# A change to a kernel

A Trainium2 kernel in Tile for eight cores. Each change is traced through the code before it is run; then its result is given, and at the end why.

## The inputs

From the reference program:

~~~python
kernel_name = 'mk_xattn_ffn_d2_seqx_r8_5a8808'
~~~

The reference program's inputs, by name, type and shape, before any split over the cores:

~~~text
x: bfloat16 [32, 128, 128]
ctx_1024: bfloat16 [32, 128, 128]
L0_xattn_W_q: bfloat16 [128, 128]
L0_xattn_W_k: bfloat16 [128, 128]
L0_xattn_W_v: bfloat16 [128, 128]
L0_xattn_W_o: bfloat16 [128, 128]
L0_ffn_norm_w: bfloat16 [128]
L0_ffn_wq: bfloat16 [128, 2048]
L0_ffn_keys: bfloat16 [8, 32, 2, 128]
L0_ffn_expert_down: bfloat16 [1024, 128]
L0_ffn_expert_up: bfloat16 [1024, 128]
L1_xattn_Wq: bfloat16 [128, 128]
L1_xattn_bq: bfloat16 [128]
L1_xattn_Wk: bfloat16 [128, 128]
L1_xattn_bk: bfloat16 [128]
L1_xattn_Wv: bfloat16 [128, 128]
L1_xattn_bv: bfloat16 [128]
L1_xattn_Wo: bfloat16 [128, 128]
L1_xattn_bo: bfloat16 [128]
L1_ffn_rhs: bfloat16 [128, 128]
~~~

## The kernel

This version passes the check below.

~~~python
import numpy as np
from ml_dtypes import bfloat16
import concourse.tile as tile
from concourse import bass, mybir
DT = mybir.dt
BF, FP, HF = DT.bfloat16, DT.float32, DT.float16
ALU = mybir.AluOpType
AF = mybir.ActivationFunctionType
AX = mybir.AxisListType.X
PSUM = bass.MemoryType.PSUM
NB = 4
STRIDE = (1, 2, 4, 8)
NK = (128, 64, 32, 16)
KOFF = (0, 128, 192, 224)
POFF = (0, 0, 64, 96)
RS8 = 1.0 / float(np.sqrt(8.0))
MAGIC = 12582912.0
BLOCK = object()
class Op:
    __slots__ = ("eng", "name", "fn", "args", "kw")
    def __init__(self, eng, name, fn, args, kw):
        self.eng, self.name, self.fn, self.args, self.kw = eng, name, fn, args, kw
class Alloc:
    __slots__ = ("tag", "make", "uses")
    def __init__(self, tag, make, uses):
        self.tag, self.make, self.uses = tag, make, uses
class Eng:
    def __init__(self, tag, real):
        self._tag, self._real = tag, real
    def __getattr__(self, name):
        fn = getattr(self._real, name)
        return lambda *a, **k: Op(self._tag, name, fn, a, k)
def _box(ap):
    dims = ap.ap
    ps = dims[0][0]
    p0, f0 = divmod(ap.offset, ps) if ps else (0, ap.offset)
    f1 = f0 + sum(st * (n - 1) for st, n in dims[1:])
    return p0, p0 + dims[0][1] - 1, f0, f1
def _cols(ap):
    n = 1
    for _, k in ap.ap[1:]:
        n *= k
    return n
class Streams:
    LAT = {"PE": 195, "ACT": 100, "DVE": 100, "POOL": 110}
    def __init__(self, avail, slots):
        self.free = {"PE": 0, "ACT": 1500, "DVE": 200, "POOL": 200}
        self.acc = {}
        self.avail = avail
        self.slots = slots
        self.owner = {}
        self.warm = False
        self.now = 0
    def aps(self, op):
        ws, rs = [], []
        first = True
        for k, a in list(enumerate(op.args)) + list(op.kw.items()):
            if hasattr(a, "dep_tracking_offset"):
                (ws if first else rs).append(a)
                first = False
        return ws, rs
    def dur(self, op, w, rs):
        n = _cols(w) if w is not None else 1
        psum = any(r.tensor.name in self.owner for r in rs)
        fp = w is not None and w.dtype == FP
        src = rs[0] if rs else None
        if op.eng == "PE":
            c = 0.52 if self.warm else 0.834
            n = _cols(rs[1]) if op.name == "matmul" else 128
            f = 1.0
            if src.dtype == FP:
                f = 4.0 if op.name == "matmul" else 2.0
            if op.name == "matmul" and src.ap[0][1] == 32:
                f = 0.55
            return max(27, n * c * f)
        if op.name == "preload_act_table_set":
            return 1283
        nin = max([n] + [_cols(r) for r in rs[:2]])
        if op.eng == "ACT":
            return nin * 0.833 + (145 if len(rs) > 1 else 60)
        if op.eng == "POOL":
            if op.name in ("memset", "tensor_copy"):
                return nin * 0.7 + 50
            if op.name == "tensor_scalar":
                return nin * 1.2 + 50
            return nin * 1.95 + 70
        if op.name == "memset":
            return nin * 0.5 + 60
        if op.name in ("max", "match_replace"):
            return _cols(rs[-1]) * 1.04 + 69
        if op.name == "scalar_tensor_tensor":
            return nin * 1.042 + 130
        if op.name == "tensor_scalar" and not psum:
            bf = w.dtype == BF and src.dtype == BF
            return nin * (0.27 if bf else 0.55) + 120
        if op.name == "tensor_copy" and w.dtype == BF:
            return nin * 0.52 + 66
        return nin * 1.042 + 69
    def ready(self, op):
        ws, rs = self.aps(op)
        t = 0
        for ap, wr in [(a, True) for a in ws] + [(a, False) for a in rs]:
            nm = ap.tensor.name
            b = _box(ap)
            t = max(t, self.avail.get(nm, 0))
            for ob, owr, end, eng in self.acc.get(nm, ()):
                if not (wr or owr):
                    continue
                if ob[1] < b[0] or b[1] < ob[0] or ob[3] < b[2] or b[3] < ob[2]:
                    continue
                if eng == op.eng:
                    lat = 0 if eng == "PE" else (130 if owr else 0)
                else:
                    lat = self.LAT[eng] + (70 if op.eng == "PE" else 0)
                t = max(t, end + lat)
        return max(t, self.free[op.eng])
    def done_at(self, tile):
        return max((a[2] for a in self.acc.get(tile.name, ()) if a[1]), default=0)
    def issue(self, op, start):
        ws, rs = self.aps(op)
        end = start + self.dur(op, ws[0] if ws else None, rs)
        self.free[op.eng] = end
        self.now = max(self.now, start)
        for ap, wr in [(a, True) for a in ws] + [(a, False) for a in rs]:
            nm = ap.tensor.name
            lst = self.acc.setdefault(nm, [])
            b = _box(ap)
            lst.append((b, wr, end, op.eng))
            if len(lst) > 64:
                del lst[0:16]
            own = self.owner.get(nm)
            if own and op.eng != "PE":
                own[1] -= 1
                if own[1] == 0:
                    self.slots[own[0]].append(end + 100)
        return op.fn(*op.args, **op.kw)
    def run(self, streams):
        live = [[pr, g, None, True, None] for pr, g in streams]
        while live:
            cands = []
            progress = False
            for st in list(live):
                if st[3]:
                    try:
                        st[2] = st[1].send(st[4])
                    except StopIteration:
                        live.remove(st)
                        progress = True
                        continue
                    st[4] = None
                    st[3] = False
                req = st[2]
                if req is BLOCK:
                    st[3] = True
                    continue
                if isinstance(req, Alloc):
                    sl = self.slots[req.tag]
                    if not sl:
                        continue
                    t = sl.pop(0)
                    tile = req.make()
                    self.owner[tile.name] = [req.tag, req.uses]
                    self.avail[tile.name] = t
                    st[3], st[4] = True, tile
                    progress = True
                    break
                t = self.ready(req)
                key = (t, st[0])
                cands.append((t, st[0], st, req.eng))
            else:
                if not cands:
                    if progress:
                        continue
                    assert not live, "streams are stuck"
                    return
                t, _, st, eng = min(cands, key=lambda c: c[0])
                t, _, st, eng = min((c for c in cands if c[3] == eng and c[0] <= t + 200), key=lambda c: c[1])
                st[4] = self.issue(st[2], t)
                st[3] = True
def input_shard_spec():
    return {
        "x": (("core_a", "core_b", "hbm"), None, None),
        "ctx_1024": (("core_a", "core_b", "hbm"), None, None),
    }
def _consts():
    i = np.arange(128)
    idm = np.eye(128, dtype=np.float32)
    sel = np.zeros((128, 1024), np.float32)
    e = np.arange(1024)
    for base in (0, 64):
        sel[base + e // 32, e] = 1.0
        sel[base + 32 + e % 32, e] = 1.0
    selA = np.zeros((128, 4, 128), np.float32)
    selB = np.zeros((128, 4, 128), np.float32)
    for g in range(4):
        selA[g, g, :] = 1.0
        for j in (1, 2, 3):
            selB[j * 4 + g, g, POFF[j]:POFF[j] + NK[j]] = 1.0
    row = np.zeros((128, 128), np.float32)
    row[0] = 1.0
    cb = np.concatenate(
        [idm, sel, selA.reshape(128, 512), selB.reshape(128, 512), row], 1
    ).astype(bfloat16)
    inv = 1.0 / 10000.0 ** (np.arange(0, 8, 2, dtype=np.float64) / 8.0)
    fr = np.outer(i, inv)
    c = np.repeat(np.cos(fr), 2, axis=1)
    s = np.repeat(np.sin(fr), 2, axis=1)
    s[:, 0::2] *= -1.0
    mask = np.zeros((128, 16), np.float32)
    mask[i, i // 8] = 1.0
    eps = np.zeros((128, 2), np.float32)
    eps[:, 0] = 1e-5
    eps[:, 1] = 1e-10
    cf = np.concatenate([idm, c, s, mask, eps, -c, -s], 1).astype(np.float32)
    return cb, cf
def kernel(tc, ins, outs):
    nc = tc.nc
    out = outs[0]
    V, S, G, T = Eng("DVE", nc.vector), Eng("ACT", nc.scalar), Eng("POOL", nc.gpsimd), Eng("PE", nc.tensor)
    cbn, cfn = _consts()
    cbd = nc.inline_tensor(cbn, name="k_cb")
    cfd = nc.inline_tensor(cfn, name="k_cf")
    from contextlib import ExitStack
    with ExitStack() as ctx:
        cp = ctx.enter_context(tc.tile_pool(name="const", bufs=1))
        wk = ctx.enter_context(tc.tile_pool(name="work", bufs=4))
        psP = ctx.enter_context(tc.tile_pool(name="psP", bufs=1, space=PSUM))
        pa = ExitStack()
        psA = pa.enter_context(tc.tile_pool(name="psA", bufs=1, space=PSUM))
        def bank(tag, dt=FP, uses=1):
            def make():
                pool = pools["B"] if tag in ("W0", "W1") else psA if tag == "X" else psP
                return pool.tile([128, 512 if dt == FP else 1024], dt, tag=tag, name=tag, bufs=BUFS.get(tag, 1))
            return Alloc(tag, make, uses)
        def tbank(dt=FP, uses=1):
            return bank("t", dt, uses)
        pools = {}
        BUFS = {"S": 3, "X": 2}
        nc.scalar.preload_act_table_set("natural_log_exp_and_others")
        x_sb = cp.tile([128, NB, 128], BF, name="x_sb")
        c_sb = cp.tile([128, NB, 128], BF, name="c_sb")
        cf = cp.tile([128, cfn.shape[1]], FP, name="cf")
        cb = cp.tile([128, cbn.shape[1]], BF, name="cb")
        w0 = cp.tile([128, 4, 128], BF, name="w0")
        w1 = cp.tile([128, 5, 128], BF, name="w1")
        wq = cp.tile([128, 2048], BF, name="wq")
        ky = cp.tile([128, 2, 2, 128], BF, name="ky")
        ed = cp.tile([128, 8, 128], BF, name="ed")
        eu = cp.tile([128, 8, 128], BF, name="eu")
        vecs = cp.tile([128, 5], BF, name="vecs")
        bo_pad = cp.tile([128, 128], BF, name="bo_pad")
        nc.sync.dma_start(out=x_sb[:], in_=ins["x"].rearrange("b t d -> t b d"))
        nc.scalar.dma_start(out=cb[:, 0:128], in_=cbd[:, 0:128])
        nc.scalar.dma_start(out=w0[:, 0, :], in_=ins["L0_xattn_W_q"][:, :])
        nc.sync.dma_start(out=c_sb[:], in_=ins["ctx_1024"].rearrange("b t d -> t b d"))
        nc.scalar.dma_start(out=cf[:], in_=cfd[:, :])
        for k, n in enumerate(("W_k", "W_v", "W_o")):
            nc.sync.dma_start(out=w0[:, k + 1, :], in_=ins["L0_xattn_" + n][:, :])
        nc.sync.dma_start(out=cb[:, 128:], in_=cbd[:, 128:])
        nc.sync.dma_start(out=wq[:], in_=ins["L0_ffn_wq"][:, :])
        nc.sync.dma_start(
            out=ky[:],
            in_=ins["L0_ffn_keys"].rearrange("(c h) k p j -> (h k) c p j", c=2),
        )
        nc.sync.dma_start(out=ed[:], in_=ins["L0_ffn_expert_down"].rearrange("(n p) d -> p n d", p=128))
        nc.sync.dma_start(out=eu[:], in_=ins["L0_ffn_expert_up"].rearrange("(n p) d -> p n d", p=128))
        for k, n in enumerate(("xattn_Wq", "xattn_Wk", "xattn_Wv", "xattn_Wo", "ffn_rhs")):
            nc.sync.dma_start(out=w1[:, k, :], in_=ins["L1_" + n][:, :])
        for k, n in enumerate(("L0_ffn_norm_w", "L1_xattn_bq", "L1_xattn_bk", "L1_xattn_bv")):
            nc.gpsimd.dma_start(out=vecs[:, k:k + 1], in_=ins[n].rearrange("(p o) -> p o", o=1))
        nc.gpsimd.memset(bo_pad[:], 0.0)
        nc.gpsimd.dma_start(out=bo_pad[0:1, :], in_=ins["L1_xattn_bo"].rearrange("(o p) -> o p", o=1))
        idb = cb[:, 0:128]
        sel = cb[:, 128:1152]
        selA = cb[:, 1152:1664].rearrange("p (g k) -> p g k", g=4)
        selB = cb[:, 1664:2176].rearrange("p (g k) -> p g k", g=4)
        onesrow = cb[:, 2176:2304]
        idf = cf[:, 0:128]
        ropeC = cf[:, 128:136]
        ropeS = cf[:, 136:144]
        hmask = cf[:, 144:160]
        eps5 = cf[:, 160:161]
        eps10 = cf[:, 161:162]
        nropeC = cf[:, 162:170]
        nropeS = cf[:, 170:178]
        lnexp, reload = [], []
        done = set()
        def after(later, earlier):
            tc.add_manual_dep(later.ins, earlier.ins.name,
                              mybir.DependencyInfo(mybir.DependencyClass.NoSync, mybir.DependencyReason.DATA),
                              reason="act table order")
        def ln_stats(src, tag):
            mv = wk.tile([128, NB, 2], FP, tag="mv" + tag, name="mv", bufs=1)
            for b in range(NB):
                st = wk.tile([128, 6], FP, tag="bnst", name="st", bufs=8)
                yield V.bn_stats(st[:], src[:, b, :])
                yield V.bn_aggr(mv[:, b, :], st[:])
            return mv
        def rsq(v, scale, bias, tag, bufs=4):
            r = wk.tile(list(v.shape), FP, tag="rs" + tag, name="r", bufs=bufs)
            i1 = yield S.activation(r[:], v, AF.Ln, bias=bias, scale=scale)
            if reload:
                after(i1, reload[-1])
            lnexp.append((yield S.activation(r[:], r[:], AF.Exp, scale=-0.5)))
            return r
        ones = cp.tile([128, 128], BF, name="ones")
        Kpad = cp.tile([128, NB, 16, 32], BF, name="Kpad")
        Qpad = cp.tile([128, NB, 16, 32], BF, name="Qpad")
        Vh = cp.tile([128, NB, 16, 9], HF, name="Vh")
        Vl = cp.tile([128, NB, 16, 9], HF, name="Vl")
        nw = cp.tile([128, 1], FP, name="nw")
        def fills():
            yield V.memset(ones[:], 1.0)
            for pad in (Qpad, Kpad):
                yield V.memset(pad[:].rearrange("p b h d -> p (b h) d")[:, :, 24:32], 0.0)
            yield V.memset(Kpad[:].rearrange("p b h d -> p (b h) d")[:, :, 24:25], 1.0)
            yield G.memset(Vh[:, :, :, 8:9], 1.0)
            yield G.memset(Vl[:, :, :, 8:9], 0.0)
            done.add("fill")
        xT = cp.tile([128, NB, 128], BF, name="xT")
        ctxT = cp.tile([128, NB, 128], BF, name="ctxT")
        wqT = cp.tile([128, 1, 128], BF, name="wqT")
        wkvT = cp.tile([128, 2, 128], BF, name="wkvT")
        woT = cp.tile([128, 1, 128], FP, name="woT")
        cs = cp.tile([128, 128], FP, name="cs")
        stats0 = {}
        def tcopy(eng, dst, src, n, ident, tag):
            p = yield bank(tag, BF)
            for k in range(n):
                yield T.transpose(p[:, k * 128:(k + 1) * 128], src(k), ident)
            yield eng(dst, p[:, 0:n * 128].rearrange("p (n t) -> p n t", n=n))
        def start_x():
            yield from tcopy(S.copy, xT[:], lambda k: x_sb[:, k, :], NB, idb, "t")
            yield from tcopy(S.copy, ctxT[:], lambda k: c_sb[:, k, :], NB, idb, "X")
            yield from tcopy(S.copy, woT[:], lambda k: w0[:, 3, :], 1, idb, "l0")
            done.add("x")
        def start_w():
            yield from tcopy(V.tensor_copy, wqT[:], lambda k: w0[:, 0, :], 1, idb, "X")
            p = yield bank("l1")
            yield T.matmul(p[:, 0:128], ones[:], wqT[:, 0, :], start=True, stop=True)
            yield S.copy(cs[:], p[:, 0:128])
            yield from tcopy(V.tensor_copy, wkvT[:], lambda k: w0[:, 1 + k, :], 2, idb, "l0")
            yield V.tensor_copy(nw[:], vecs[:, 0:1])
            done.add("w")
        def start_s():
            mv = yield from ln_stats(x_sb, "0")
            stats0["mv"] = mv
            stats0["r"] = yield from rsq(mv[:, :, 1], 1.0, eps5, "0", 1)
            done.add("s0")
        QTAG = ("t", "l1", "S", "S")
        def qkv(b0, nb=1):
            n = 16 * nb
            mv0, r0 = stats0["mv"], stats0["r"]
            pa_ = yield bank(QTAG[b0], FP, 6)
            pq, pk, pv = pa_[:, 0:128], pa_[:, 128:256], pa_[:, 256:384]
            for i in range(nb):
                yield T.matmul(pq[:, i * 128:(i + 1) * 128], xT[:, b0 + i, :], wqT[:, 0, :], start=True, stop=True)
            for i in range(nb):
                yield T.matmul(pk[:, i * 128:(i + 1) * 128], ctxT[:, b0 + i, :], wkvT[:, 0, :], start=True, stop=True)
            for i in range(nb):
                yield T.matmul(pv[:, i * 128:(i + 1) * 128], ctxT[:, b0 + i, :], wkvT[:, 1, :], start=True, stop=True)
            W_ = 128 * nb
            vh3 = Vh[:, b0:b0 + nb].rearrange("p b h d -> p (b h) d")[:, :, 0:8]
            vl3 = Vl[:, b0:b0 + nb].rearrange("p b h d -> p (b h) d")[:, :, 0:8]
            pv3 = pv[:, 0:W_].rearrange("p (n d) -> p n d", d=8)
            yield S.copy(vh3, pv3)
            u1 = wk.tile([128, n, 8], FP, tag="t1k", name="u1", bufs=2)
            u2 = wk.tile([128, n, 4, 2], FP, tag="t2k", name="u2", bufs=2)
            yield V.tensor_tensor(u1[:], pk[:, 0:W_].rearrange("p (n d) -> p n d", d=8),
                            ropeC.unsqueeze(1).to_broadcast([128, n, 8]), op=ALU.mult)
            sw = pk[:, 0:W_].rearrange("p (n k two) -> p n k two", k=4, two=2)
            sS = ropeS.rearrange("p (k two) -> p k two", two=2)
            for a in (0, 1):
                yield V.tensor_tensor(u2[:, :, :, a], sw[:, :, :, 1 - a],
                                sS[:, :, a].unsqueeze(1).to_broadcast([128, n, 4]), op=ALU.mult)
            fk = wk.tile([128, n, 8], FP, tag="ropef", name="f", bufs=4)
            yield G.tensor_tensor(fk[:], u1[:], u2[:].rearrange("p n k two -> p n (k two)"), op=ALU.add)
            t1 = wk.tile([128, nb, 16, 8], FP, tag="t1q", name="t1", bufs=2)
            t2 = wk.tile([128, nb, 16, 4, 2], FP, tag="t2q", name="t2", bufs=2)
            cC = nropeC.unsqueeze(1).to_broadcast([128, 16, 8])
            sS = nropeS.rearrange("p (k two) -> p k two", two=2)
            tt = []
            for i in range(nb):
                t = wk.tile([128, 16, 8], FP, tag="tq", name="t", bufs=4)
                yield V.scalar_tensor_tensor(t[:].rearrange("p h d -> p (h d)"), cs[:], mv0[:, b0 + i, 0:1],
                                       pq[:, i * 128:(i + 1) * 128], op0=ALU.mult, op1=ALU.subtract)
                tt.append(t)
            for i in range(nb):
                r = r0[:, b0 + i:b0 + i + 1]
                yield V.scalar_tensor_tensor(t1[:, i], tt[i][:], r, cC, op0=ALU.mult, op1=ALU.mult)
                sw = tt[i][:].rearrange("p h (k two) -> p h k two", two=2)
                for a in (0, 1):
                    yield V.scalar_tensor_tensor(t2[:, i, :, :, a], sw[:, :, :, 1 - a], r,
                                           sS[:, :, a].unsqueeze(1).to_broadcast([128, 16, 4]), op0=ALU.mult, op1=ALU.mult)
            fq = wk.tile([128, n, 8], FP, tag="ropef", name="f", bufs=4)
            yield (V if b0 < 2 else G).tensor_tensor(fq[:], t1[:].rearrange("p b h d -> p (b h) d"),
                                                t2[:].rearrange("p b h k two -> p (b h) (k two)"), op=ALU.add)
            for pad, f, lo in ((Kpad, fk, 8), (Qpad, fq, 16)):
                dst = pad[:, b0:b0 + nb].rearrange("p b h d -> p (b h) d")
                hi = dst[:, :, 0:16] if lo == 16 else dst[:, :, 0:32].rearrange("p n (a d) -> p n a d", a=2)[:, :, :, 0:8]
                if lo == 16:
                    hi = hi.rearrange("p n (a d) -> p n a d", a=2)
                yield S.copy(hi, f[:].unsqueeze(2).to_broadcast([128, n, 2, 8]))
                yield (V if b0 == 0 else G).tensor_tensor(dst[:, :, lo:lo + 8], f[:], dst[:, :, 0:8], op=ALU.subtract)
            yield V.tensor_tensor(vl3, pv3, vh3, op=ALU.subtract)
        x1 = cp.tile([128, NB, 128], FP, name="x1")
        ATAG = ("l0", "l1", "l0", "l1")
        STAG = ("X", "S", "X", "S")
        def attn0(b):
            tag = ATAG[b]
            ROWS = [slice(32 * j, 32 * j + 32) for j in range(4)]
            def tr(srcs, name):
                p = yield bank(tag, BF)
                for i, src in enumerate(srcs):
                    for g in range(4):
                        yield T.transpose(p[:, (4 * i + g) * 128:(4 * i + g + 1) * 128],
                                    src[:, b, 4 * g:4 * g + 4, :].rearrange("p h d -> p (h d)"), idb)
                n = 4 * len(srcs)
                dst = wk.tile([128, n, 128], BF, tag=name, name=name)
                yield S.copy(dst[:], p[:, 0:128 * n].rearrange("p (g t) -> p g t", g=n))
                return dst
            def scores(c, lhs, rhs):
                sc = []
                for a in (0, 1):
                    sc.append((yield bank(STAG[b])))
                for g in range(4):
                    for a in (0, 1):
                        r = ROWS[2 * c + a]
                        yield T.matmul(sc[a][:, g * 128:(g + 1) * 128], lhs[r, g, :], rhs[r, g, :], start=True, stop=True)
                return sc
            KQ = yield from tr((Kpad, Qpad), "KQ")
            KT, QT = KQ[:, 0:4, :], KQ[:, 4:8, :]
            qh = Qpad[:, b].rearrange("p (g j) d -> p j g d", j=4)
            for c in range(2):
                sc = yield from scores(c, QT, KT)
                for a in (0, 1):
                    yield V.tensor_reduce(qh[:, 2 * c + a, :, 24], sc[a][:].rearrange("p (g k) -> p g k", g=4), axis=AX, op=ALU.max, negate=True)
            QM = yield from tr((Qpad,), "QM")
            done.add("h%d" % b)
            Ps = []
            for c in range(2):
                sc = yield from scores(c, KT, QM)
                for a in (0, 1):
                    P = wk.tile([128, 4, 128], HF, tag="P0", name="P", bufs=12)
                    yield S.activation(P[:].rearrange("p g q -> p (g q)"), sc[a][:], AF.Exp, scale=RS8)
                    Ps.append(P)
            done.add("e%d" % b)
            po = yield bank(tag, FP, 2)
            po3 = po[:, 0:144].rearrange("p (h d) -> p h d", h=16)
            for j in range(4):
                for g in range(4):
                    h = 4 * g + j
                    yield T.matmul(po3[:, h, :], Ps[j][:, g, :], Vh[:, b, h, :], start=True, stop=False)
                    yield T.matmul(po3[:, h, :], Ps[j][:, g, :], Vl[:, b, h, :], start=False, stop=True)
            rin = wk.tile([128, 16], FP, tag="rin0", name="rin")
            yield V.reciprocal(rin[:], po3[:, :, 8])
            o = wk.tile([128, 16, 8], FP, tag="o", name="o")
            yield V.tensor_tensor(o[:], po3[:, :, 0:8], rin[:].unsqueeze(2).to_broadcast([128, 16, 8]), op=ALU.mult)
            p = yield bank(tag)
            yield T.transpose(p[:, 0:128], o[:].rearrange("p h d -> p (h d)"), idf)
            oT = wk.tile([128, 128], FP, tag="oT", name="oT")
            yield S.copy(oT[:], p[:, 0:128])
            p2 = yield bank(tag)
            yield T.matmul(p2[:, 0:128], oT[:], woT[:, 0, :], start=True, stop=True)
            yield V.tensor_tensor(x1[:, b, :], p2[:, 0:128], x_sb[:, b, :], op=ALU.add)
            st = wk.tile([128, 6], FP, tag="bnst", name="st", bufs=8)
            mv = wk.tile([128, 2], FP, tag="mvf", name="mv")
            yield V.bn_stats(st[:], x1[:, b, :])
            yield V.bn_aggr(mv[:], st[:])
            r = yield from rsq(mv[:, 1:2], 1.0 + 1e-5, eps10, "f", 4)
            y = wk.tile([128, 128], FP, tag="y", name="y")
            yield V.tensor_scalar(y[:], x1[:, b, :], mv[:, 0:1], r[:], op0=ALU.subtract, op1=ALU.mult)
            p = yield bank(tag, FP, 2)
            yield T.transpose(p[:, 0:128], y[:], idf)
            yield S.copy(yT[:, b, :], p[:, 0:128])
            yield S.activation(ywT[:, b, :], p[:, 0:128], AF.Copy, scale=nw[:, 0:1])
            done.add("y%d" % b)
        M = cp.tile([128, 512], FP, name="M")
        edT = cp.tile([128, 8, 128], BF, name="edT")
        def prep_m():
            kyT = cp.tile([128, 2, 2, 128], BF, name="kyT")
            p = yield tbank(BF)
            for c in range(2):
                for q in range(2):
                    yield T.transpose(p[:, (2 * c + q) * 128:(2 * c + q + 1) * 128], ky[:, c, q, :], idb)
            yield S.copy(kyT[:].rearrange("p c q j -> p (c q j)"), p[:, 0:512])
            wT = cp.tile([128, 16, 128], BF, name="wT")
            for hh in range(2):
                p = yield tbank(BF)
                for k in range(8):
                    yield T.transpose(p[:, k * 128:(k + 1) * 128], wq[:, (8 * hh + k) * 128:(8 * hh + k + 1) * 128], idb)
                yield (S.copy if hh else V.tensor_copy)(wT[:, 8 * hh:8 * hh + 8, :], p[:].rearrange("p (k d) -> p k d", k=8))
            pm = yield tbank()
            for h in range(8):
                for q in range(2):
                    yield T.matmul(pm[:, (2 * h + q) * 32:(2 * h + q + 1) * 32], wT[:, 2 * h + q, :],
                             kyT[:, h // 4, q, (h % 4) * 32:(h % 4) * 32 + 32], start=True, stop=True)
            yield V.tensor_scalar(M[:], pm[:], nw[:, 0:1], None, op0=ALU.mult)
            p = yield tbank(BF)
            for k in range(8):
                yield T.transpose(p[:, k * 128:(k + 1) * 128], ed[:, k, :], idb)
            yield S.copy(edT[:], p[:].rearrange("p (k d) -> p k d", k=8))
            done.add("M")
        wT1 = cp.tile([128, 4, 128], BF, name="wT1")
        Kbd = cp.tile([128, NB, 4, 256], BF, name="Kbd")
        VA = cp.tile([128, NB, 4, 9], BF, name="VA")
        VB = cp.tile([128, NB, 4, 27], BF, name="VB")
        qr = cp.tile([128, 128], BF, name="qr")
        rsb = cp.tile([128, 128], FP, name="rsb")
        def prep_l1():
            p = yield tbank(BF)
            for k in range(4):
                yield T.transpose(p[:, k * 128:(k + 1) * 128], w1[:, k, :], idb)
            yield S.copy(wT1[:], p[:, 0:512].rearrange("p (k d) -> p k d", k=4))
            yield G.memset(Kbd[:, :, :, 240:256], 0.0)
            pk = yield tbank()
            yield T.matmul(pk[:], wT1[:, 1, :], ctxT[:].rearrange("p b t -> p (b t)"), start=True, stop=True)
            KT1 = cp.tile([128, NB, 128], BF, name="KT1")
            yield S.activation(KT1[:].rearrange("p b t -> p (b t)"), pk[:], AF.Identity, bias=vecs[:, 2:3])
            for g in range(4):
                for j in range(4):
                    yield G.tensor_scalar(Kbd[:, :, g, KOFF[j]:KOFF[j] + NK[j]], KT1[:, :, ::STRIDE[j]],
                                    hmask[:, 4 * g + j:4 * g + j + 1], 1.0, op0=ALU.mult, op1=ALU.mult)
            cTp = cp.tile([128, NB, 128], BF, name="cTp")
            yield G.memset(cTp[:, :, 112:128], 0.0)
            for j in (1, 2, 3):
                yield G.tensor_copy(cTp[:, :, POFF[j]:POFF[j] + NK[j]], ctxT[:, :, ::STRIDE[j]])
            yield G.memset(VA[:, :, :, 8:9], 1.0)
            pv = yield tbank(FP, 4)
            for b in range(NB):
                yield T.matmul(pv[:, b * 128:(b + 1) * 128], ctxT[:, b, :], wT1[:, 2, :], start=True, stop=True)
            pv5 = pv[:].rearrange("p (b g j d) -> p b g j d", b=NB, g=4, j=4)
            for b in range(NB):
                yield S.copy(VA[:, b, :, 0:8], pv5[:, b, :, 0, :])
            yield G.memset(VB[:], 0.0)
            pv = yield tbank(FP, 3)
            for b in range(NB):
                yield T.matmul(pv[:, b * 128:(b + 1) * 128], cTp[:, b, :], wT1[:, 2, :], start=True, stop=True)
            pv5 = pv[:].rearrange("p (b g j d) -> p (b g) j d", b=NB, g=4, j=4)
            for j in (1, 2, 3):
                lo, hi = POFF[j], POFF[j] + NK[j]
                yield G.memset(VB[lo:hi, :, :, 9 * j - 1:9 * j], 1.0)
                yield S.copy(VB[lo:hi].rearrange("p b g d -> p (b g) d")[:, :, 9 * j - 9:9 * j - 1], pv5[lo:hi, :, j, :])
            p = yield tbank(BF)
            yield T.transpose(p[:, 0:128], w1[:, 4, :], idb)
            rT = cp.tile([128, 128], FP, name="rT")
            yield V.tensor_copy(rT[:], p[:, 0:128])
            am = cp.tile([128, 4], FP, name="am")
            yield V.tensor_reduce(am[:, 0:1], rT[:], axis=AX, op=ALU.max, apply_absolute_value=True)
            yield V.tensor_scalar(am[:, 1:2], am[:, 0:1], 1e-12, 1.0 / 127.0, op0=ALU.max, op1=ALU.mult)
            yield V.reciprocal(am[:, 2:3], am[:, 1:2])
            yield V.tensor_scalar(rT[:], rT[:], am[:, 2:3], 127.0, op0=ALU.mult, op1=ALU.min)
            yield V.tensor_scalar(rT[:], rT[:], -127.0, MAGIC, op0=ALU.max, op1=ALU.add)
            qT = cp.tile([128, 128], BF, name="qT")
            yield V.tensor_scalar(qT[:], rT[:], MAGIC, None, op0=ALU.subtract)
            p = yield tbank(BF)
            yield T.transpose(p[:, 0:128], qT[:], idb)
            yield S.copy(qr[:], p[:, 0:128])
            p = yield tbank()
            yield T.matmul(p[:, 0:128], am[:, 1:2].to_broadcast([128, 128]), idf, start=True, stop=True)
            yield S.copy(rsb[:], p[:, 0:128])
            done.add("l1")
        x2 = cp.tile([128, NB, 128], FP, name="x2")
        yT = cp.tile([128, NB, 128], FP, name="yT")
        ywT = cp.tile([128, NB, 128], BF, name="ywT")
        GT = cp.tile([128, NB, 8, 128], BF, name="GT")
        gel = []
        gdone = [0] * NB
        def ffn_h():
            while "M" not in done or not all("y%d" % b in done for b in range(NB)):
                yield BLOCK
            for b in range(NB):
                for c in range(2):
                    ph = yield bank("l%d" % c)
                    for k in range(4):
                        yield T.matmul(ph[:, k * 128:(k + 1) * 128], edT[:, 4 * c + k, :], ywT[:, b, :], start=True, stop=True)
                    gi = yield S.activation(GT[:, b, 4 * c:4 * c + 4].rearrange("p k t -> p (k t)"), ph[:], AF.Gelu)
                    after(gi, gel[-1] if gel else lnexp[-1])
                    gel.append(gi)
                    gdone[b] += 1
                    if (b, c) == (NB - 1, 1):
                        rl = yield S.preload_act_table_set("natural_log_exp_and_others")
                        after(rl, gel[-1])
                        reload.append(rl)
                        done.add("reload")
        r1q, wq_, fq_, pq_ = [], [], [], []
        hold = set()
        simT = [None] * NB
        nthr = [None] * NB
        def topk(b):
            pm = yield tbank(FP, 2)
            yield T.matmul(pm[:], yT[:, b, :], M[:], start=True, stop=True)
            hl = wk.tile([128, 8, 2, 64], BF, tag="hl", name="hl", bufs=2)
            pm3 = pm[:].rearrange("p (h k) -> p h k", h=8)
            yield S.copy(hl[:, :, 0, :], pm3)
            yield V.tensor_tensor(hl[:, :, 1, :], pm3, hl[:, :, 0, :], op=ALU.subtract)
            hold.add(b)
            sim = wk.tile([128, 8, 64], FP, tag="sim", name="sim", bufs=2)
            yield G.tensor_tensor(sim[:], hl[:, :, 0, :], hl[:, :, 1, :], op=ALU.add)
            p = yield tbank(BF)
            for h in range(8):
                yield T.transpose(p[:, h * 128:(h + 1) * 128], hl[:, h].rearrange("p a k -> p (a k)"), idb)
            sT = wk.tile([128, 8, 128], BF, tag="sT", name="sT")
            yield S.copy(sT[:], p[:].rearrange("p (h t) -> p h t", h=8))
            simT[b] = sT
            m8 = wk.tile([128, 8, 2, 8], FP, tag="m8", name="m8")
            rest = wk.tile([128, 8, 32], FP, tag="rest", name="rest", bufs=2)
            cand = wk.tile([128, 8, 91], FP, tag="cand", name="cand", bufs=2)
            for h in range(8):
                yield V.max(m8[:, h, 0, :], sim[:, h, 0:32])
            yield G.tensor_tensor(cand[:, :, 0:32], sim[:, :, 32:64], m8[:, :, 0, 0:1].to_broadcast([128, 8, 32]), op=ALU.add)
            for h in range(8):
                yield V.max(m8[:, h, 1, :], sim[:, h, 32:64])
            o = 64
            for i0, i1, nj in ((1, 2, 8), (2, 4, 5), (4, 5, 3), (5, 8, 2)):
                n = i1 - i0
                yield G.tensor_tensor(cand[:, :, o:o + n * nj].rearrange("p h (i j) -> p h i j", i=n),
                                m8[:, :, 0, i0:i1].unsqueeze(3).to_broadcast([128, 8, n, nj]),
                                m8[:, :, 1, 0:nj].unsqueeze(2).to_broadcast([128, 8, n, nj]), op=ALU.add)
                o += n * nj
            for h in range(8):
                yield V.match_replace(rest[:, h, :], m8[:, h, 0, :], sim[:, h, 0:32], -1e30)
            yield G.tensor_tensor(cand[:, :, 32:64], rest[:], m8[:, :, 1, 0:1].to_broadcast([128, 8, 32]), op=ALU.add)
            hold.discard(b)
            ca = wk.tile([128, 8, 8], FP, tag="ca", name="ca")
            cr = wk.tile([128, 8, 91], FP, tag="cr", name="cr", bufs=2)
            c2 = wk.tile([128, 8, 8], FP, tag="c2", name="c2")
            for h in range(8):
                yield V.max(ca[:, h, :], cand[:, h, :])
            for h in range(8):
                yield V.match_replace(cr[:, h, :], ca[:, h, :], cand[:, h, :], -1e30)
            for h in range(8):
                yield V.max(c2[:, h, :], cr[:, h, :])
            th = wk.tile([128, 2, 8], FP, tag="th", name="th")
            yield V.scalar_tensor_tensor(th[:, 0, :], ca[:, :, 0], -4e-6, c2[:, :, 7], op0=ALU.mult, op1=ALU.add)
            yield V.tensor_scalar(th[:, 0, :], th[:, 0, :], 0.0, None, op0=ALU.max)
            yield V.tensor_scalar(th[:, 1, :], th[:, 0, :], -1.0, None, op0=ALU.mult)
            nthr[b] = th
            done.add("k%d" % b)
        units = [(b, h) for b in range(NB) for h in range(8)]
        def ex_s():
            for b, h in units:
                while nthr[b] is None or len(r1q) > 1:
                    yield BLOCK
                r1 = wk.tile([128, 8, 128], BF, tag="r1", name="r1", bufs=5)
                for c in range(2):
                    sp = yield bank("S")
                    yield T.matmul(sp[:], simT[b][:, h, :], sel[:, c * 512:(c + 1) * 512], start=True, stop=True)
                    yield S.activation(r1[:, 4 * c:4 * c + 4].rearrange("p k t -> p (k t)"), sp[:], AF.Relu, bias=nthr[b][:, 1, h:h + 1])
                r1q.append((b, h, r1))
        def ex_m():
            for _ in units:
                while not r1q or len(wq_) > 4:
                    yield BLOCK
                b, h, r1 = r1q.pop(0)
                r2 = wk.tile([128, 8, 128], BF, tag="r2", name="r2", bufs=3)
                yield V.tensor_scalar(r2[:], r1[:], 0.0, nthr[b][:, 0, h:h + 1], op0=ALU.is_gt, op1=ALU.mult)
                if h < 6 and not hold and len(pq_) < 1 and sch.free["POOL"] < sch.free["DVE"] + 300:
                    pq_.append((b, h, r1, r2))
                else:
                    wq_.append((b, h, r1, 1))
                    wq_.append((b, h, r2, 1))
            done.add("m")
        def ex_p():
            while "m" not in done or pq_:
                if not pq_:
                    yield BLOCK
                    continue
                b, h, r1, r2 = pq_[0]
                rm = wk.tile([128, 8, 128], BF, tag="rm", name="rm", bufs=4)
                yield G.tensor_tensor(rm[:], r1[:], r2[:], op=ALU.add)
                pq_.pop(0)
                wq_.append((b, h, rm, 2))
        def ex_w():
            while any(x not in done for x in ("e0", "e2", "w", "x")):
                yield BLOCK
            pa.close()
            pools["B"] = ctx.enter_context(tc.tile_pool(name="psB", bufs=1, space=PSUM, reuse_waits="tile"))
            sch.slots["W0"], sch.slots["W1"] = [[t] for t in sch.slots.pop("X")]
            for b in range(NB):
                got, W = 0, []
                while got < 16:
                    while not wq_:
                        yield BLOCK
                    i = min(range(len(wq_)), key=lambda i: (wq_[i][0], sch.done_at(wq_[i][2])))
                    _, h, r, n = wq_.pop(i)
                    got += n
                    if h:
                        sch.warm = True
                    for k in range(8):
                        if len(W) <= k // 4:
                            w = yield bank("W%d" % (k // 4))
                            W.append(w[:].rearrange("p (k t) -> p k t", k=4))
                            first = True
                        else:
                            first = False
                        yield T.matmul(W[k // 4][:, k % 4, :], r[:, k, :], idb, start=first, stop=True, skip_group_check=True)
                fq_.append((b, W))
        def ex_f():
            for _ in range(NB):
                while not fq_ or gdone[fq_[0][0]] < 2:
                    yield BLOCK
                b, W = fq_.pop(0)
                gw = wk.tile([128, 8, 128], BF, tag="gw", name="gw", bufs=2)
                for c in range(2):
                    yield V.tensor_tensor(gw[:, 4 * c:4 * c + 4], W[c], GT[:, b, 4 * c:4 * c + 4], op=ALU.mult)
                p = yield tbank()
                for k in range(8):
                    yield T.matmul(p[:, 0:128], gw[:, k, :], eu[:, k, :], start=(k == 0), stop=(k == 7))
                yield V.tensor_tensor(x2[:, b, :], p[:, 0:128], x1[:, b, :], op=ALU.add)
                done.add("x2%d" % b)
        mp1 = cp.tile([128, NB, 128], BF, name="mp1")
        nc.gpsimd.memset(mp1[:], 0.0)
        res = cp.tile([128, NB, 128], BF, name="res")
        def layer1(b):
            def lb(dt=FP, uses=1):
                return bank("l%d" % (b % 2), dt, uses)
            st = wk.tile([128, 6], FP, tag="bnst", name="st", bufs=8)
            mv = wk.tile([128, 2], FP, tag="mv1", name="mv")
            yield V.bn_stats(st[:], x2[:, b, :])
            yield V.bn_aggr(mv[:], st[:])
            r = yield from rsq(mv[:, 1:2], 1.0, eps5, "1", 4)
            z = wk.tile([128, 128], BF, tag="z1", name="z")
            yield V.tensor_scalar(z[:], x2[:, b, :], mv[:, 0:1], r[:], op0=ALU.subtract, op1=ALU.mult)
            p = yield lb(BF)
            yield T.transpose(p[:, 0:128], z[:], idb)
            zT1 = wk.tile([128, 128], BF, tag="zT1", name="zT1")
            yield S.copy(zT1[:], p[:, 0:128])
            p = yield lb()
            yield T.matmul(p[:, 0:128], wT1[:, 0, :], zT1[:], start=True, stop=True)
            QT1 = wk.tile([128, 128], BF, tag="QT1", name="QT1")
            yield S.activation(QT1[:], p[:, 0:128], AF.Identity, bias=vecs[:, 1:2])
            for c in range(2):
                sc = yield lb(FP, 4)
                yield T.matmul(sc[:], QT1[:], Kbd[:, b, 2 * c:2 * c + 2, :].rearrange("p g k -> p (g k)"), start=True, stop=True)
                s3 = sc[:].rearrange("p (g k) -> p g k", g=2)
                for j in range(4):
                    yield V.tensor_reduce(mp1[:, b, 4 * j + 2 * c:4 * j + 2 * c + 2], s3[:, :, KOFF[j]:KOFF[j] + NK[j]], axis=AX, op=ALU.max, negate=True)
            p = yield lb(BF)
            yield T.transpose(p[:, 0:128], mp1[:, b, :], idb)
            mT = wk.tile([128, 128], BF, tag="mT1", name="mT")
            yield S.copy(mT[:], p[:, 0:128])
            P = wk.tile([128, 4, 2, 128], BF, tag="P1", name="P", bufs=2)
            for c in range(2):
                sc = yield lb()
                s4 = sc[:].rearrange("p (g a q) -> p g a q", g=2, a=2)
                for g in (2 * c, 2 * c + 1):
                    for a, sl in ((0, selA), (1, selB)):
                        yield T.matmul(s4[:, g % 2, a, :], Kbd[:, b, g, a * 128:(a + 1) * 128], QT1[:], start=True, stop=False)
                        yield T.matmul(s4[:, g % 2, a, :], sl[:, g, :], mT[:], start=False, stop=True)
                yield S.activation(P[:, 2 * c:2 * c + 2].rearrange("p g a q -> p (g a q)"), sc[:], AF.Exp, scale=RS8)
            po = yield lb(FP, 2)
            po3 = po[:, 0:144].rearrange("p (g d) -> p g d", g=4)
            for g in range(4):
                yield T.matmul(po3[:, g, 0:9], P[:, g, 0, :], VA[:, b, g, :], start=True, stop=True)
                yield T.matmul(po3[:, g, 9:36], P[:, g, 1, :], VB[:, b, g, :], start=True, stop=True)
            po4 = po[:, 0:144].rearrange("p (h d) -> p h d", h=16)
            rin = wk.tile([128, 16], FP, tag="rin", name="rin")
            yield V.reciprocal(rin[:], po4[:, :, 8])
            o = wk.tile([128, 16, 8], BF, tag="o1", name="o")
            yield V.tensor_tensor(o[:], po4[:, :, 0:8], rin[:].unsqueeze(2).to_broadcast([128, 16, 8]), op=ALU.mult)
            p = yield lb(BF)
            yield T.transpose(p[:, 0:128], o[:].rearrange("p h d -> p (h d)"), idb)
            oT = wk.tile([128, 128], BF, tag="oT1", name="oT")
            yield S.activation(oT[:], p[:, 0:128], AF.Identity, bias=vecs[:, 3:4])
            p2 = yield lb()
            yield T.matmul(p2[:, 0:128], oT[:], wT1[:, 3, :], start=True, stop=False)
            yield T.matmul(p2[:, 0:128], onesrow, bo_pad[:], start=False, stop=True)
            x3 = wk.tile([128, 128], FP, tag="x3", name="x3")
            yield V.tensor_tensor(x3[:], p2[:, 0:128], x2[:, b, :], op=ALU.add)
            st = wk.tile([128, 6], FP, tag="bnst", name="st", bufs=8)
            mv = wk.tile([128, 2], FP, tag="mv2", name="mv")
            yield V.bn_stats(st[:], x3[:])
            yield V.bn_aggr(mv[:], st[:])
            r = yield from rsq(mv[:, 1:2], 1.0, eps5, "2", 4)
            z = wk.tile([128, 128], FP, tag="z2", name="z")
            yield V.tensor_scalar(z[:], x3[:], mv[:, 0:1], None, op0=ALU.subtract)
            a = wk.tile([128, 4], FP, tag="a2", name="a")
            yield V.tensor_reduce(a[:, 0:1], z[:], axis=AX, op=ALU.max, apply_absolute_value=True)
            yield V.tensor_scalar(a[:, 2:3], a[:, 0:1], r[:], 1e-12, op0=ALU.mult, op1=ALU.max)
            yield V.tensor_scalar(a[:, 1:2], a[:, 2:3], 1.0 / 127.0, None, op0=ALU.mult)
            yield V.reciprocal(a[:, 3:4], a[:, 1:2])
            yield V.tensor_scalar(z[:], z[:], r[:], a[:, 3:4], op0=ALU.mult, op1=ALU.mult)
            yield V.tensor_scalar(z[:], z[:], 127.0, -127.0, op0=ALU.min, op1=ALU.max)
            q = wk.tile([128, 128], BF, tag="q2", name="q")
            yield V.tensor_scalar(q[:], z[:], MAGIC, MAGIC, op0=ALU.add, op1=ALU.subtract)
            p = yield lb(BF)
            yield T.transpose(p[:, 0:128], q[:], idb)
            qT = wk.tile([128, 128], BF, tag="qT2", name="qT")
            yield S.copy(qT[:], p[:, 0:128])
            p = yield lb()
            yield T.matmul(p[:, 0:128], qT[:], qr[:], start=True, stop=True)
            f = wk.tile([128, 128], FP, tag="f2", name="f")
            yield V.scalar_tensor_tensor(f[:], p[:, 0:128], a[:, 1:2], rsb[:], op0=ALU.mult, op1=ALU.mult)
            yield V.tensor_tensor(res[:, b, :], f[:], x3[:], op=ALU.add)
        def chain(*gs):
            for g in gs:
                yield from g
        def when(*xs):
            while not all(x in done for x in xs):
                yield BLOCK
        every = cp.tile([128, NB, 8, 128], BF, name="every")
        with tc.collective(replica_groups=[list(range(8))], shared_outs=[every[:]], sems=NB) as cc:
            def gather(b):
                cc.remote_dma_broadcast_einops(every[:, b], res[:, b, :], remote_sem=cc.sems[b], repeat="R p f -> S p R f")
                cc.wait_inc(cc.sems[b], 16, acquire=[every[:, b]])
                nc.sync.dma_start(out=out.rearrange("(r b) t d -> b t r d", r=8)[b], in_=every[:, b])
                yield from ()
            avail = {}
            for t, ns in ((x_sb, 3000), (cb, 3000), (c_sb, 4000), (cf, 3600), (w0, 4100), (wq, 8000), (ky, 8500),
                          (ed, 10000), (eu, 11300), (w1, 12100), (vecs, 6000), (bo_pad, 10000)):
                avail[t.name] = ns
            sch = Streams(avail, {"S": [0, 0, 0], "X": [0, 0], "t": [0], "l0": [0], "l1": [0]})
            E = mybir.EngineType
            with tc.manual_schedule(engines={E.PE, E.Activation, E.DVE, E.Pool}):
                sch.run([
                    (0, chain(fills())),
                    (1, start_x()),
                    (2, start_w()),
                    (3, start_s()),
                    (10, chain(when("s0", "w", "x", "fill"), qkv(0), attn0(0))),
                    (13, chain(when("s0", "w", "x", "fill"), qkv(1), attn0(1))),
                    (16, chain(when("s0", "w", "x", "fill"), qkv(2), when("h0"), attn0(2))),
                    (19, chain(when("s0", "w", "x", "fill"), qkv(3), when("h1"), attn0(3))),
                    (14, chain(when("w"), prep_m())),
                    (11, chain(when("y0", "M"), topk(0))),
                    (24, chain(when("k1", "y2"), topk(2))),
                    (23, chain(when("y1", "M", "k0"), topk(1), when("y3", "k2"), topk(3))),
                    (40, chain(when("x", "w"), prep_l1())),
                    (30, ffn_h()),
                    (12, ex_s()),
                    (4, ex_m()),
                    (22, ex_w()),
                    (50, ex_p()),
                    (9, ex_f()),
                    (7, chain(when("x20", "l1", "reload"), layer1(0), gather(0), when("x22"), layer1(2), gather(2))),
                    (8, chain(when("x21", "l1", "reload"), layer1(1), gather(1), when("x23"), layer1(3), gather(3))),
                ])
~~~

## The check

Each version is built for the chip and then run in the instruction-level simulator with its race detector on. The run must end, and the outputs must be finite and agree with the reference within bounds. A version can fail by a data race, a semaphore race, a deadlock, NaN or inf, wrong values, a read of memory that it has not written, or a refusal by the build. The simulator fills memory that was never written with NaN and refuses most reads of bytes that still belong to an earlier tile. Tile gives a tile its slot at its first write; tiles of one tag take their slots in the order in which the code first writes them, while other ready work may be reordered; a deadlock over slots is found when the kernel is built.

## Change 1, to the kernel above

~~~diff
--- before.py
+++ after.py
@@ -135,7 +135,7 @@
                     self.slots[own[0]].append(end + 100)
         return op.fn(*op.args, **op.kw)
     def run(self, streams):
-        live = [[pr, g, None, True, None] for pr, g in streams]
+        live = [[pr, g, None, True, None, None] for pr, g in streams]
         while live:
             cands = []
             progress = False
@@ -161,12 +161,16 @@
                     tile = req.make()
                     self.owner[tile.name] = [req.tag, req.uses]
                     self.avail[tile.name] = t
-                    st[3], st[4] = True, tile
+                    st[3], st[4], st[5] = True, tile, tile.name
                     progress = True
                     break
                 t = self.ready(req)
                 key = (t, st[0])
-                cands.append((t, st[0], st, req.eng))
+                pr = st[0]
+                own = self.owner.get(st[5])
+                if pr >= 20 and own and own[1] > 0 and own[0] != "W1":
+                    pr = 6 + pr / 100
+                cands.append((t, pr, st, req.eng))
             else:
                 if not cands:
                     if progress:
~~~

### Trace

1. Hunk 1 adds a sixth field, `st[5]`, to each stream record. Hunk 2 stores the last allocated PSUM tile's name there. It also replaces the candidate priority with `6 + pr / 100` when `pr >= 20`, the tile still has uses left, and its tag is not `W1`. No instruction, shape, tag, bank count or semaphore is altered; only the emission order can move.

2. Is the new Python sound? Before any Alloc, `st[5]` is None, and `self.owner.get(None)` returns None, so the priority stays. `own` is the list `[tag, uses]`, so `own[1] > 0` and `own[0]` are legal. `key` was unused already. The candidate keeps four fields, and `min(... key=lambda c: c[1])` compares numbers.

3. Which streams move? Those at 22 (`ex_w`), 23 and 24 (`topk`), 30 (`ffn_h`) and 40 (`prep_l1`), to 6.22, 6.23, 6.24, 6.30 and 6.40. `ex_m` (4) stays ahead; `layer1` (7, 8), `ex_f` (9), `attn0` (10 to 19) and `ex_s` (12) now yield to a bank holder. `ex_w` is raised only for its first four matmuls per block: after `W1` is allocated the test is false.

4. Can the emission loop now reach "streams are stuck"? Slots go in list order and ignore priority. On `S` and `X`, hold-and-wait exists only where `scores` takes two banks. On `S`, three slots face two such streams, plus `ex_s` and `qkv`, which hold one and release it. Two pair-takers holding one each leave a third slot, so one completes.

5. `X` has two slots for `attn0(0)` and `attn0(2)`. If stream 2 took one between the two Exps of c=0, stream 0 would take the other for c=1 and both would stick. Stream 2 waits for `h0`, then must issue 8 transposes and a copy of its KQ before asking for X. Stream 0's matmuls are ready about 170 after the QM copy, stream 2's transposes about 100 after; that lies inside the 200 window, so priority 10 beats 16 on PE. On ACT the Exps are ready no later, and 10 beats 16 again. A raised `prep_l1` copy delays both through the same `free["ACT"]` without reversing them. At c=1 stream 0 needs no further X, so a slot taken then is harmless.

6. Single-slot tags `t`, `l0`, `l1`: a holder of one never requests another bank before its evacuation op. `topk` frees `pm` after two reads, then asks for the next. A new tile's first write is emitted only after the former tile's last counted reader, so per-engine queues contain no slot cycle there.

7. SBUF rings carry no slot accounting. Could `r1` (5 buffers) be overrun while `ex_w` waits for `W0`, which waits for `ex_f`, which waits for Gelu on ACT? Count with `ex_w` holding a popped r1: `wq_` may be r2, pair, pair = 5 entries, where `len(wq_) > 4` blocks `ex_m`; `r1q` holds 2. Total r1 is 1 + 2 + 2 = 5. With a popped rm and three pairs it is 3 + 2 = 5. An item in `pq_` is released by the POOL add, which does not depend on W. The gates, rather than priority, bound this.

8. `r2` (3 buffers): pairs give 3. A fourth arises only with a `pq_` item, whose add needs one of 4 `rm` buffers. `hl`, `sim` and `cand` have 2 buffers, but `topk` calls are chained by `k0`, `k1`, `k2`, so they run one after another.

9. Activation tables: a raised Gelu cannot pass Ln or Exp of layer 0, since `ffn_h` waits for every `y`. Each y follows its Exps and `rsq`. `after(gi, ...)` and `layer1`'s wait for `reload` keep the remainder. Relu, Copy and Identity sit in every set as filler, per the Trainium skill's ScalarE page.

10. Races: real dependencies and semaphores come from the framework, whatever the emission order. Cross-stream reads such as `simT`, `nthr`, `GT` and `x2` remain gated by lists and `done`, so writes are emitted before reads. `pa.close()` still waits for `e0`, `e2`, `w`, `x`, by which time both X slots are returned, and `slots.pop("X")` yields two.

11. Numerical order: accumulation in W may change which r comes first within a block, but `first` follows emission and the sums are fp32. The forecast is a pass. The riskiest point is a changed interleaving meeting the r1 ring while W is full, closed by `len(r1q) > 1` and `len(wq_) > 4`.

Verdict before the run: it passes the check (chance of passing: 85 in 100).

### Result

The version deadlocked.

~~~text
concourse.bass_interp.DeadlockException: Deadlock detected!
Tile r2_1109 (needed by I-1110, InstTensorScalarPtr from kernel.py::136) is waiting for a slot of tag 'r2' (without tag= or offset=, a tile's tag is its name) of pool 'work' (bufs=3); all of that tag's slots are held by r2_1006, r2_1027, r2_1069.
If the tiles on a line above must be live at the same time, raise bufs= for their tag or give some of them another tag.
Core 0, ins I-1123, InstTensorScalarPtr from kernel.py::136 deadlocked waiting for instruction I-1110, InstTensorScalarPtr from kernel.py::136 to start in instruction I-1123
Core 0, ins I-1125, InstTensorTensor from kernel.py::136 deadlocked waiting for instruction I-1110, InstTensorScalarPtr from kernel.py::136 to complete in instruction I-1125
Core 0, ins I-1139, InstMatmult from kernel.py::136 deadlocked waiting for instru
~~~

## Trying a fix

I-1110 is ex_m's write of r2_1109; r2_1006, r2_1027 and r2_1069 hold all 3 slots, and I-1123 and I-1125 wait behind it. The message is cut at I-1139, a matmul: likely it precedes the holders' reads on PE. `len(wq_) > 4` does not count r2: ex_w picks by `done_at`, so an r1 can leave before an older r2. After r1, r1, the queue r2, r2 admits a pair, giving three r2 in four entries, and then a fourth; `pq_` and the popped item are uncounted too. `pr = 6 + pr / 100` reordered emission into this gap. A repair must emit a ring's next write only after a previous holder's last reader. Counting at ex_s, ex_m and ex_p does so and keeps the priority; r1 (5) and rm (4) have the same gap.

~~~diff
--- before.py
+++ after.py
@@ -590,4 +590,5 @@
         r1q, wq_, fq_, pq_ = [], [], [], []
         hold = set()
+        held = {"r1": 0, "r2": 0, "rm": 0}
         simT = [None] * NB
         nthr = [None] * NB
@@ -645,6 +646,7 @@
         def ex_s():
             for b, h in units:
-                while nthr[b] is None or len(r1q) > 1:
+                while nthr[b] is None or len(r1q) > 1 or held["r1"] > 4:
                     yield BLOCK
+                held["r1"] += 1
                 r1 = wk.tile([128, 8, 128], BF, tag="r1", name="r1", bufs=5)
                 for c in range(2):
@@ -655,7 +657,8 @@
         def ex_m():
             for _ in units:
-                while not r1q or len(wq_) > 4:
+                while not r1q or len(wq_) > 4 or held["r2"] > 2:
                     yield BLOCK
                 b, h, r1 = r1q.pop(0)
+                held["r2"] += 1
                 r2 = wk.tile([128, 8, 128], BF, tag="r2", name="r2", bufs=3)
                 yield V.tensor_scalar(r2[:], r1[:], 0.0, nthr[b][:, 0, h:h + 1], op0=ALU.is_gt, op1=ALU.mult)
@@ -663,17 +666,20 @@
                     pq_.append((b, h, r1, r2))
                 else:
-                    wq_.append((b, h, r1, 1))
-                    wq_.append((b, h, r2, 1))
+                    wq_.append((b, h, r1, 1, "r1"))
+                    wq_.append((b, h, r2, 1, "r2"))
             done.add("m")
         def ex_p():
             while "m" not in done or pq_:
-                if not pq_:
+                if not pq_ or held["rm"] > 3:
                     yield BLOCK
                     continue
                 b, h, r1, r2 = pq_[0]
+                held["rm"] += 1
                 rm = wk.tile([128, 8, 128], BF, tag="rm", name="rm", bufs=4)
                 yield G.tensor_tensor(rm[:], r1[:], r2[:], op=ALU.add)
                 pq_.pop(0)
-                wq_.append((b, h, rm, 2))
+                held["r1"] -= 1
+                held["r2"] -= 1
+                wq_.append((b, h, rm, 2, "rm"))
         def ex_w():
             while any(x not in done for x in ("e0", "e2", "w", "x")):
@@ -688,5 +694,5 @@
                         yield BLOCK
                     i = min(range(len(wq_)), key=lambda i: (wq_[i][0], sch.done_at(wq_[i][2])))
-                    _, h, r, n = wq_.pop(i)
+                    _, h, r, n, tag = wq_.pop(i)
                     got += n
                     if h:
@@ -700,4 +706,5 @@
                             first = False
                         yield T.matmul(W[k // 4][:, k % 4, :], r[:, k, :], idb, start=first, stop=True, skip_group_check=True)
+                    held[tag] -= 1
                 fq_.append((b, W))
         def ex_f():
~~~

Each write to r1, r2 or rm is now emitted only when fewer than 5, 3 or 4 tiles await readers, so the emission order itself satisfies these slot waits. The counters fall only after the eighth matmul or the Pool add. No SBUF is added. An empty `wq_` leaves too few r2 tiles for its gate to stop ex_m. The remaining risk is the shifted order meeting another uncounted ring, such as P0, or a late `pq_` item at a block boundary; this looks moderate. Chance of passing: 80 in 100.

The patched version passed the check.

The run confirms that the three counters together remove the deadlock; no run tested any one of them alone, and the patched version was not run on a chip. The patch cures the fault and keeps the priority change, giving up emitting a write ahead of the readers that free its slot. "A repair must emit" is too strong: enough `bufs` for every live tile is another way. The place of I-1139 on PE stays a guess.

## Why change 1 failed

Tile gives a tile its slot at its first write. If every first write is emitted while fewer than `bufs` tiles of its tag still await a reader's emission, the emission order itself satisfies the slot waits. Emitted sooner, the write can block DVE ahead of work that PE needs before it reaches those readers. One possible route is `ex_f`'s `gw` multiplies, which free the W banks.

Before the change only the emission order protected these lines: the gate was the same.

On a chip. The build stops while the instructions are being ordered, so no program exists and nothing reaches a chip.

The trace in hindsight. Steps 7 and 8 went wrong. Step 8 says "`r2` (3 buffers): pairs give 3. A fourth arises only with a `pq_` item". Step 7 ran only a popped r1 with r2, pair, pair, and a popped rm. A popped r2 was never run: two pairs left are four entries, the gate is open, and the next write makes 1 + 2 + 1 = 4 live r2 tiles. `wq_.pop(i)` before the matmul loop, beside `bufs=3`, showed this.

Step 7's "The gates, rather than priority, bound this" is false for r1 too once `pq_` is counted: a popped r1, one in `wq_` beside two r2 entries, one in `pq_`, one taken by `ex_m` and two in `r1q` make six against five buffers. Its claim that the POOL add "does not depend on W" also fails: the add needs an rm slot, no gate limited rm to 4, and the W matmuls release rm tiles. The patched version bounds all three rings.

Step 8's closing of the `pq_` case through 4 `rm` buffers does not follow: a spare rm slot does not keep an r2 in `pq_` from being live when `ex_m` writes another. Step 6's "no slot cycle there" covers PSUM only. Step 11 repeats the error where it calls the risk closed by `len(r1q) > 1` and `len(wq_) > 4`.

Step 1's "No instruction" is altered and "only the emission order can move" are too strong: `ex_m` picks the Pool route by `not hold`, `len(pq_) < 1` and `sch.free["POOL"] < sch.free["DVE"] + 300`, which depend on the emission order. A new order can therefore change how many Pool adds and W matmuls are emitted, and which ring holds the tiles.

To carry over. When a change alters emission priorities, recount each ring's live tiles at every gate, including a tile popped from its queue but not yet read by an emitted instruction. By the code's own numbers, a gate on queue length bounds a ring only if that count stays within `bufs`.
